# A change to a kernel

A Trainium2 kernel in raw Bass. Each change is traced through the code before it is run; then its result is given, and at the end why.

## The inputs

From the reference program:

~~~python
kernel_name = 'mk_decoder_preln_d4_seqx_r8_38d19d'
~~~

The reference program's inputs, by name, type and shape:

~~~text
x: float32 [32, 64, 256]
ctx_2048: float32 [32, 64, 256]
mask_Bx1xSxS_fk0: float32 [32, 1, 64, 64]
L0_attn_Wq: float32 [256, 256]
L0_attn_bq: float32 [256]
L0_attn_Wk: float32 [256, 256]
L0_attn_bk: float32 [256]
L0_attn_Wv: float32 [256, 256]
L0_attn_bv: float32 [256]
L0_attn_Wo: float32 [256, 256]
L0_attn_bo: float32 [256]
L0_xattn_w: float32 [256]
L0_xattn_u: float32 [256]
L0_ffn_w_gate: float32 [1024, 256]
L0_ffn_w_up: float32 [1024, 256]
L0_ffn_w_down: float32 [256, 1024]
L1_attn_wq: float32 [256, 256]
L1_attn_wk: float32 [256, 64]
L1_attn_wv: float32 [256, 64]
L1_attn_wo: float32 [256, 256]
L1_xattn_Wq: float32 [256, 256]
L1_xattn_Wg: float32 [256, 256]
L1_xattn_bg: float32 [256]
L1_xattn_Wkv: float32 [512, 256]
L1_xattn_Wo: float32 [256, 256]
L1_ffn_w1: float32 [704, 256]
L1_ffn_w2: float32 [704, 256]
L1_ffn_w3: float32 [256, 704]
L2_attn_Win: float32 [1024, 256]
L2_attn_Wconv: float32 [512, 1, 4]
L2_attn_bconv: float32 [512]
L2_attn_Wx: float32 [160, 512]
L2_attn_Wdt: float32 [512, 128]
L2_attn_bdt: float32 [512]
L2_attn_Wout: float32 [256, 512]
L2_attn_A_log: float32 [512, 16]
L2_attn_D: float32 [512]
L2_xattn_Wq: float32 [256, 256]
L2_xattn_Wk: float32 [256, 256]
L2_xattn_Wv: float32 [256, 256]
L2_xattn_Wo: float32 [256, 256]
L2_xattn_gate: float32 [1, 32, 1, 1]
L2_ffn_gate_W_packed: int32 [2048, 128]
L2_ffn_gate_scales: float32 [2048, 8]
L2_ffn_up_W_packed: int32 [2048, 128]
L2_ffn_up_scales: float32 [2048, 8]
L2_ffn_down_W_packed: int32 [256, 1024]
L2_ffn_down_scales: float32 [256, 64]
L3_attn_Wqkv: float32 [8192, 256]
L3_attn_Wz: float32 [4096, 256]
L3_attn_Wb: float32 [32, 256]
L3_attn_Wa: float32 [32, 256]
L3_attn_conv_w: float32 [8192, 4]
L3_attn_dt_bias: float32 [32]
L3_attn_A_log: float32 [32]
L3_attn_norm_w: float32 [128]
L3_attn_Wout: float32 [256, 4096]
L3_xattn_decay: float32 []
L3_xattn_W_in: float32 [256, 256]
L3_xattn_b_in: float32 [256]
L3_xattn_W_out: float32 [256, 256]
L3_xattn_b_out: float32 [256]
L3_xattn_gamma: float32 [256]
L3_xattn_beta: float32 [256]
L3_ffn_gate_w: float32 [256, 32]
L3_ffn_wg: float32 [32, 256, 96]
L3_ffn_wu: float32 [32, 256, 96]
L3_ffn_wd: float32 [32, 96, 256]
L3_ffn_sg: float32 [256, 192]
L3_ffn_su: float32 [256, 192]
L3_ffn_sd: float32 [192, 256]
~~~

## The kernel

This version passes the check below. Parts that the changes do not touch are left out, as marked.

~~~python
from contextlib import ExitStack
import numpy as np
import concourse.bass as bass
from concourse import mybir
F32 = mybir.dt.float32
BF16 = mybir.dt.bfloat16
I32 = mybir.dt.int32
ALU = mybir.AluOpType
ACT = mybir.ActivationFunctionType
AX = mybir.AxisListType
P = 128
B, S, D = 32, 64, 256
TOK = B * S
NT = TOK // P
# ... lines 15 to 17 left out
NCH = TOK // CH
TPC = CH // P
MAGIC = 12582912.0
LN_EPS = 1e-5
# ... lines 22 to 30 left out
class Scope:
    def __init__(self, nc, g, ctx, tag):
        self.nc, self.g, self.ctx, self.tag = nc, g, ctx, tag
    def sb(self, name, shape, dt=F32):
        return self.ctx.enter_context(self.nc.sbuf_tensor(f"{self.tag}_{name}", shape, dt))
# ... lines 36 to 41 left out
    def retire(self, sems):
        self.g.used = self.g.used + sems
class Core:
    pass
def load_resident(nc, g, x, ident):
    xv = x.rearrange("(t b) s d -> (b s) t d", b=BPT)
    with nc.Block() as block:
        @block.sync
        def _(sp):
            sp.dma_start(g.ident[:, :], ident).then_inc(g.x_loaded[0], 16)
            for i in range(NCH):
                sp.dma_start(g.X[:, i * TPC:(i + 1) * TPC, :], xv[:, i * TPC:(i + 1) * TPC, :]).then_inc(g.x_loaded[i], 16)
        @block.gpsimd
# ... lines 55 to 69 stand in the diff
        stats_ready, rstd_ready, nm_ready, xd_ready, xa_ready, t0_ready, t1_ready = g.norm_sems
        with nc.Block() as block:
            @block.sync
            def _(sp):
                for sem in used:
                    sp.sem_clear(sem)
                if early is not None:
                    early(sp)
            @block.vector
            def _(dve):
                def stats(i):
                    if awaited is not None:
                        dve.wait_ge(awaited[i], 32 if i == 0 else 16)
                    for t in range(i * TPC, (i + 1) * TPC):
                        dve.bn_stats(st[:, t, :], g.X[:, t, :])
                    dve.drain()
# ... lines 86 to 115 stand in the diff
                    act.activation(rs[:, tiles], mv[:, tiles, 1], ACT.Ln, bias=g.eps[:, 0:1])
                    act.drain()
# ... lines 118 to 137 stand in the diff
                    copy(i)
            @block.tensor
            def _(pe):
                for i in range(NCH if turned else 0):
                    pe.wait_ge(xd_ready, n0 + i + 1)
                    pe.wait_ge(xa_ready, n0 + i + 1)
                    for c in range(DC):
                        for j in range(TPC):
                            src = g.XN[:, i * TPC + j, c * P:(c + 1) * P] if step == 1 else g.XN[:, i * TPC + j, c::2]
                            mm = pe.transpose(pt[:, i, c, j * P:(j + 1) * P], src, g.ident[:, :])
                        mm.then_inc(t0_ready if c == 0 else t1_ready, 1)
def attention(nc, g, tag, norm, w, hd, scale, rope=False, bias=False, mask_dram=None, gate=None):
# ... lines 150 to 158 left out
    with ExitStack() as ctx:
# ... lines 160 to 183 left out
        rs = s.sb("rs", [P, DC, P])
# ... lines 185 to 194 left out
        def early(sp):
            for dst, name in consts:
                sp.dma_start(dst[tuple(slice(None) for _ in dst.shape)], w[name]).then_inc(w_loaded, 16)
# ... lines 198 to 221 left out
        with nc.Block() as block:
# ... lines 223 to 259 left out
            def _(pe):
# ... lines 261 to 393 left out
                schedule(first, tile)
                finish()
            @block.scalar
            def _(act):
                act.preload_act_table_set("natural_log_exp_and_others")
                act.wait_ge(w_loaded, nl)
                act.sem_inc(pm_free, 1)
                if gate is not None:
                    act.activation(tg[:, :], tg[:, :], ACT.Exp, scale=2.0).then_inc(tg_ready, 1)
# ... lines 403 to 415 left out
                def values(p):
                    take(act, v_ready)
                    act.sem_inc(xs_free, 1)
                    for u in range(2):
                        half = slice(u * S, (u + 1) * S)
# ... lines 421 to 427 left out
                def softmax(par, p, h):
                    sl = scale if mask_dram is None or p else 1.0
                    take(act, sub_ready)
                    act.activation(flat(sc[par][:, 2 * h:2 * h + 2, :]), flat(sc[par][:, 2 * h:2 * h + 2, :]), ACT.Exp, scale=sl)
# ... lines 432 to 436 left out
                def sums():
                    take(act, o_ready)
                    act.activation(flat(rs[:, :, :]), po[:, 1, :], ACT.Ln)
                    act.drain()
                    act.activation(flat(rs[:, :, :]), flat(rs[:, :, :]), ACT.Exp, scale=-1.0).then_inc(rs_ready, 1)
# ... lines 442 to 473 left out
            def _(dve):
# ... lines 475 to 501 left out
                def softmax(i, par, p, between=None):
# ... lines 503 to 505 left out
                    if p == 0:
                        m = causal[:, :] if mask_dram is None else flat(mall[:, i:i + 1, :])
                        for r in range(4):
                            if mask_dram is None:
                                dve.tensor_tensor(dst[:, r, :, :], src[:, r, :, :], bcm(m, nh), ALU.add)
                            else:
                                dve.scalar_tensor_tensor(dst[:, r, :, :], src[:, r, :, :], scale, bcm(m, nh), ALU.mult, ALU.add)
# ... lines 513 to 515 left out
                    for h in range(2):
                        if h and between is not None:
                            between()
                        for r in (2 * h, 2 * h + 1):
                            dve.tensor_reduce(mx[:, r, :], src[:, r, :, :], AX.X, ALU.max)
# ... lines 521 to 524 left out
                        for r in (2 * h, 2 * h + 1):
                            last = dve.scalar_tensor_tensor(dst[:, r, :, :], src[:, r, :, :], F32_MIN, bc(mx[:, r, :], S), ALU.max, ALU.subtract) \
                                if guard else dve.tensor_tensor(dst[:, r, :, :], src[:, r, :, :], bc(mx[:, r, :], S), ALU.subtract)
# ... lines 528 to 530 left out
                def divide(p):
                    take(dve, rs_ready)
                    ps = po[:, 0, :].rearrange("p (c t) -> p c t", c=DC)
                    if NP == 1:
                        dve.tensor_tensor(oT[:, :, :], ps, rs[:, :, :], ALU.mult).then_inc(oT_ready, 1)
                    elif p == 0:
                        dve.tensor_tensor(oa[:, :, :], ps, rs[:, :, :], ALU.mult)
                    else:
                        for c in range(DC):
                            dve.scalar_tensor_tensor(ob[:, c, :], ps[:, c, :], tg[:, c:c + 1], rs[:, c, :], ALU.mult, ALU.mult)
                        dve.drain()
                        dve.tensor_tensor(oT[:, :, :], oa[:, :, :], ob[:, :, :], ALU.add).then_inc(oT_ready, 1)
                    dve.drain().then_inc(po_free, 1)
# ... lines 544 to 549 stand in the diff
                    if NP == 1:
                        turned(1, 0)
# ... lines 552 to 578 left out
def l0_attn(nc, g, a):
    w = {"wqk": a["l0a_wqk"], "wrot": a["l0a_wrot"], "wv": a["l0a_wv"], "wo": a["l0a_wo"], "kmask": a["kmask16"],
         "osel": a["osel16"], "rope": a["rope16"], "bcol": a["l0a_bcol"], "bo": a["l0a_bo"], "causal": a["causal"]}
    attention(nc, g, "a0", "0a", w, hd=16, scale=16 ** -0.5, rope=True, bias=True)
def l1_attn(nc, g, a):
    w = {"wqk": a["l1a_wqk"], "wv": a["l1a_wv"], "wo": a["l1a_wo"], "kmask": a["kmask8"], "osel": a["osel8"],
         "causal": a["causal"]}
    attention(nc, g, "a1", "1a", w, hd=8, scale=8 ** -0.5)
# ... lines 587 to 591 left out
def l0_xattn(nc, g, a):
    with ExitStack() as ctx:
# ... lines 594 to 617 left out
        with nc.Block() as block:
            @block.vector
            def _(dve):
# ... lines 621 to 623 left out
                def maxima(c):
# ... lines 625 to 635 left out
                    dve.tensor_tensor(e2[c][:, :], k, om[c][:, :], ALU.subtract)
                    dve.wait_ge(prev_ready, c + 1)
                    dve.scalar_tensor_tensor(no[c][:, :], k, u, op[c][:, :], ALU.add, ALU.max)
                    dve.scalar_tensor_tensor(a2[c][:, :], op[c][:, :], w, om[c][:, :], ALU.add, ALU.subtract).then_inc(decay_ready, 1)
                    dve.drain()
                    dve.scalar_tensor_tensor(e1[c], k, u, no[c][:, :], ALU.add, ALU.subtract).then_inc(own_ready, 1)
                    dve.tensor_tensor(no[c][:, :], op[c][:, :], no[c][:, :], ALU.subtract).then_inc(prior_ready, 1)
# ... lines 643 to 663 left out
                def added(c):
                    for n in range(NCH):
                        dve.wait_ge(t_ready, c * NCH + n + 1)
                        xs = g.X[:, n * TPC:(n + 1) * TPC, c * P:(c + 1) * P]
# ... lines 668 to 673 left out
                quotient(1)
                added(0)
                added(1)
            @block.scalar
            def _(act):
                act.preload_act_table_set("natural_log_exp_and_others")
                def previous(c):
                    act.wait_ge(max_ready, c + 1)
                    act.activation(by_batch(op[c])[:, :, 1:S], by_batch(om[c])[:, :, 0:S - 1], ACT.Copy).then_inc(prev_ready, 1)
                def exponentials(c):
                    act.wait_ge(decay_ready, c + 1)
                    act.activation(a2[c][:, :], a2[c][:, :], ACT.Exp)
                    act.activation(e2[c][:, :], e2[c][:, :], ACT.Exp)
                    act.drain().then_inc(exp_ready, 1)
                    act.wait_ge(own_ready, c + 1)
                    act.activation(e1[c], e1[c], ACT.Exp)
                    act.wait_ge(prior_ready, c + 1)
                    act.activation(no[c][:, :], no[c][:, :], ACT.Exp)
                    act.drain().then_inc(exp1_ready, 1)
                def reciprocals(c):
                    act.wait_ge(den_ready, c + 1)
                    act.activation(om[c][:, :], om[c][:, :], ACT.Ln)
                    act.drain()
                    act.activation(om[c][:, :], om[c][:, :], ACT.Exp, scale=-1.0).then_inc(rcp_ready, 1)
# ... lines 698 to 711 left out
            def _(pe):
                for i in range(NCH):
                    pe.wait_ge(cx_loaded[i], 16)
                    for c in range(DC):
                        for j in range(TPC):
                            mm = pe.transpose(pt[:, c, i, j * P:(j + 1) * P], cx[i][:, j, c * P:(c + 1) * P], g.ident[:, :])
                        mm.then_inc(ct_ready, 1)
                for c in range(DC):
                    pe.wait_ge(yT_ready, c + 1)
                    for n in range(NCH):
                        for j in range(TPC):
                            t0 = n * CH + j * P
                            mm = pe.transpose(pt[:, c, n, j * P:(j + 1) * P], op[c][:, t0:t0 + P], g.ident[:, :])
                        mm.then_inc(t_ready, 1)
def bit_ffn(nc, g, tag, norm, wg_d, wu_d, wd_d, hidden, add_eps):
    HP = -(-hidden // (2 * P)) * 2 * P
    HC, HW = HP // P, HP // 2
    with ExitStack() as ctx:
# ... lines 730 to 760 left out
        py = s.ps("py", [P, D])
# ... lines 762 to 776 left out
        with nc.Block() as block:
            @block.vector
            def _(dve):
                dve.tensor_copy(identb[:, :], g.ident[:, :])
                dve.tensor_reduce(am[:, :], g.XN[:, :, :], AX.X, ALU.max, apply_absolute_value=True)
                dve.drain()
                scale_of(dve, sx[:, :], ix[:, :], am[:, :], 1 / 127).then_inc(ix_ready, 1)
                def quantised(t):
                    dve.wait_ge(xr_ready, t + 1)
                    dve.tensor_scalar(xq[:, t, :], xr[:, t, :], MAGIC, MAGIC, ALU.add, ALU.subtract).then_inc(xq_ready, 1)
# ... lines 787 to 792 left out
                def scales(t):
                    dve.drain()
                    dve.tensor_reduce(hm[:, t:t + 1], h[t % 2][:, :], AX.X, ALU.max, apply_absolute_value=True)
                    dve.drain()
                    scale_of(dve, sh[:, t:t + 1], ih[:, t:t + 1], hm[:, t:t + 1], 1 / 127).then_inc(ih_ready, 1)
                def rounded(t):
# ... lines 799 to 802 left out
                    dve.tensor_scalar(hq[t % 2][:, :], h[t % 2][:, :], MAGIC, MAGIC, ALU.add, ALU.subtract).then_inc(hq_ready, 1)
                def add(t):
# ... lines 805 to 810 stand in the diff
                    dve.wait_ge(w_loaded[k], 16)
                    last = dve.tensor_reduce(asum[:, k:k + 1], wf[k][:, :], AX.X, ALU.add, apply_absolute_value=True)
# ... lines 813 to 822 left out
                for k in range(2):
                    dve.tensor_scalar(wf[k][:, :], wf[k][:, :], -1.0, MAGIC, ALU.max, ALU.add)
                    dve.drain()
                    dve.tensor_scalar(wq[k][:, :], wf[k][:, :], MAGIC, None, ALU.subtract).then_inc(wq_ready, 1)
# ... lines 827 to 829 left out
                dve.tensor_scalar(wq[2][:, :], wf[2][:, :], MAGIC, MAGIC, ALU.add, ALU.subtract).then_inc(wq_ready, 1)
# ... lines 831 to 843 left out
            def _(act):
                act.preload_act_table_set("silu_and_others")
                def scaled_x(t):
                    act.activation(xr[:, t, :], g.XN[:, t, :], ACT.Copy, scale=ix[:, t:t + 1]).then_inc(xr_ready, 1)
# ... lines 848 to 852 left out
                def silu(t):
# ... lines 854 to 856 left out
                    act.activation(e[t % 2][:, :].rearrange("p (a b) -> p a b", a=2), pg[:, :, 0:HW], ACT.Silu,
                                   scale=gs[:, 0, t:t + 1]).then_inc(e_ready, 1)
                def scaled_h(t):
                    act.wait_ge(ih_ready, t + 1)
                    act.activation(h[t % 2][:, :], h[t % 2][:, :], ACT.Copy, scale=ih[:, t:t + 1]).then_inc(hs_ready, 1)
# ... lines 862 to 871 left out
                act.activation(wf[2][:, :], wf[2][:, :], ACT.Copy, scale=winv[:, 2:3]).then_inc(wd_scaled, 1)
                turned_x(1)
                silu(0)
                for t in range(NT):
# ... lines 876 to 881 left out
                    if t >= 1:
                        turned_h(t - 1)
                scaled_h(NT - 1)
                turned_h(NT - 1)
            @block.tensor
            def _(pe):
                def turn_x(t):
                    pe.wait_ge(xq_ready, t + 1)
                    if t:
# ... lines 891 to 952 left out
def l1_xattn(nc, g, a):
    EPS = 1e-6
    with ExitStack() as ctx:
# ... lines 956 to 963 left out
        def early(sp):
            for dst, n in loads:
                sp.dma_start(dst[tuple(slice(None) for _ in dst.shape)], a[n]).then_inc(w_loaded, 16)
# ... lines 967 to 980 left out
        py = s.ps("py", [P, 2, D])
# ... lines 982 to 990 left out
        with nc.Block() as block:
            @block.gpsimd
            def _(pool):
                for k in range(3):
                    last = pool.memset(vb[k][:, :, P:2 * P], 1.0)
                last.then_inc(ones_ready, 1)
            @block.tensor
            def _(pe):
                pe.wait_ge(w_loaded, nl)
                def job(n, kind, c):
# ... lines 1001 to 1004 left out
                    for kc in range(DC):
                        if kind == "K":
                            t0 = (n * TPC + c) * P
# ... lines 1008 to 1025 left out
                def attend(n, c):
# ... lines 1027 to 1030 left out
                    for j in range(TPC):
                        for b in range(BPT):
                            at = slice(j * P + b * S, j * P + (b + 1) * S)
# ... lines 1034 to 1036 left out
                def project(n, h):
# ... lines 1038 to 1041 left out
                    for k in range(2):
                        t0 = (2 * h + k) * P
                        for c in range(DC):
                            mm = pe.matmul(py[:, k, :], oT[n % 2][:, c, t0:t0 + P], wo[:, c, :], start=c == 0, stop=c == DC - 1)
                    mm.then_inc(y_ready, 1)
                for n in range(NCH + 1):
# ... lines 1048 to 1069 left out
                    if new:
                        job(n, "K", 3)
                        summary(n, 2)
                        summary(n, 3)
            @block.scalar
            def _(act):
                act.preload_act_table_set("natural_log_exp_and_others")
                act.wait_ge(bg_ready, 1)
                act.wait_ge(ones_ready, 1)
                def job(n, kind, c):
                    i = turn[n, (kind, c)]
                    bank = pr[i % 3]
                    act.wait_ge(job_ready, i + 1)
                    if kind == "G":
                        act.activation(eg[n % 2][:, c, :], bank[:, :], ACT.Exp, bias=bg[:, c:c + 1], scale=-1.0).then_inc(eg_ready, 1)
# ... lines 1085 to 1090 left out
                    act.activation(fe[f % 3][:, 0:w], bank[:, 0:w], ACT.Exp)
# ... lines 1092 to 1098 left out
                def inverse(n, c):
                    k = 2 * n + c
                    act.wait_ge(den_ready, k + 1)
                    act.activation(rc[c][:, :], rc[c][:, :], ACT.Ln)
                    act.drain()
                    act.activation(rc[c][:, :], rc[c][:, :], ACT.Exp, scale=-1.0).then_inc(rc_ready, 1)
# ... lines 1105 to 1122 left out
            def _(dve):
# ... lines 1124 to 1146 left out
                    dve.tensor_tensor(oT[n % 2][:, c, :], pn[:, :], rc[c][:, :], ALU.mult).then_inc(o_ready, 1)
                def add(n, h):
# ... lines 1149 to 1154 stand in the diff
                        features(n, "Q", 0)
                        features(n, "Q", 1)
# ... lines 1157 to 1181 left out
def l2_attn(nc, g, a):
    DI, N, K, R = 512, 16, 4, 128
# ... lines 1184 to 1187 left out
    with ExitStack() as ctx:
# ... lines 1189 to 1198 left out
        def early(sp):
            for dst, n in loads:
                sp.dma_start(dst[tuple(slice(None) for _ in dst.shape)], a[n]).then_inc(w_loaded, 16)
# ... lines 1202 to 1220 left out
        py = s.ps("py", [P, 2, CH])
# ... lines 1222 to 1287 left out
        with nc.Block() as block:
            @block.sync
            def _(sp):
                def store(q):
                    sp.wait_ge(bc_ready, q + 1)
                    for w in range(2):
                        sp.dma_start(bct[q % 2][:, w, :], bcs[w * N:(w + 1) * N, :]).then_inc(bc_stored, 16)
                store(0)
                for i in range(NU // 2):
                    q, n = i // (2 * N), i % N
                    if i % (2 * N) == 20 and q + 1 < NQ:
                        store(q + 1)
                    if i % (2 * N) == 0:
                        sp.wait_ge(bc_stored, 32 * (q + 1))
                    if i >= NB:
                        last = 2 * (i - NB) + 1
                        sp.wait_ge(ub_ready, last + 1)
                        sp.wait_ge(hc_ready, dve_count[last])
                        if pool_count[last]:
                            sp.wait_ge(hp_ready, pool_count[last])
                    sp.dma_start(bcn[i % NB][:, :, :], bct[q % 2][n:n + 1, :, :].broadcast_to([P, 2, CH])).then_inc(bcn_loaded[i % NB], 16)
            @block.tensor
            def _(pe):
                pe.wait_ge(w_loaded, nl)
                def job(q, j):
# ... lines 1313 to 1324 left out
                    elif kind == "X":
                        cs = slice(0, R) if c == 0 else slice(R, R + 2 * N)
# ... lines 1327 to 1351 left out
                        pe.wait_ge(skip_done, turn_ - 1)
                    pe.matmul(py[:, turn_ % 2, :], g.ident[:, :], src[:, :], start=n == 0, stop=n == N - 1).then_inc(add_done, 1)
                schedule(job, unit, lambda t: None, {})
            @block.scalar
            def _(act):
                act.preload_act_table_set("natural_log_exp_and_others")
                act.wait_ge(w_loaded, nl)
                act.activation(al[:, :, :], al[:, :, :], ACT.Exp).then_inc(a_exp, 1)
                def decay(u):
                    k, n, cc = split(u)
                    q, c = k // 2, k % 2 * 2 + cc
                    act.activation(nb(factor(u))[:, :, 1:S], nb(dt[q % 2][:, c, :])[:, :, 1:S], ACT.Exp,
                                   scale=al[:, n, c:c + 1]).then_inc(da_ready, 1)
                def job(q, j):
                    kind, c = j
                    if kind == "H":
                        out, free, uses = bank(q, j)
                        act.wait_ge(raw_ready, q * IC + c + 1)
                        act.activation(acc[:, c, :], out, ACT.Copy, scale=tap(K - 1, c)).then_inc(tap_ready, 1)
                    elif kind == "S":
# ... lines 1372 to 1374 left out
                        act.preload_act_table_set("silu_and_others")
                        if q:
                            act.activation(zs[(q - 1) % 2][:, :, :], zs[(q - 1) % 2][:, :, :], ACT.Silu).then_inc(zs_ready, 1)
                        if q < NQ:
                            if q >= 2:
                                act.wait_ge(skip_done, IC * (q - 1))
                            for k in range(IC):
                                act.wait_ge(conv_ready, q * IC + k + 1)
                                act.activation(hs[q % 2][:, k, :], acc[:, k, :], ACT.Silu, bias=tap(K, k)).then_inc(hs_ready, 1)
                        act.preload_act_table_set("natural_log_exp_and_others")
                    elif kind == "X":
# ... lines 1386 to 1394 left out
                    elif kind == "D":
                        out, free, uses = bank(q, j)
                        act.wait_ge(m_ready, q * IC + c + 1)
                        act.activation(sa[:, c % 2, :], out, ACT.Abs, bias=tap(K + 2, c))
# ... lines 1399 to 1401 left out
                        act.activation(sa[:, c % 2, :], sa[:, c % 2, :], ACT.Ln, bias=g.ones[:, 0:1]).then_inc(sp_ready, 1)
# ... lines 1403 to 1462 left out
            def _(dve):
# ... lines 1464 to 1471 left out
                def job(q, j):
# ... lines 1473 to 1494 left out
                    elif kind == "O":
                        out, free, uses = bank(q, j)
                        dve.wait_ge(o_ready, 2 * q + c + 1)
# ... lines 1498 to 1503 stand in the diff
                    dve.scalar_tensor_tensor(yy[:, c, :], hs[q % 2][:, c, :], tap(K + 3, c), py[:, t % 2, :], ALU.mult, ALU.add).then_inc(skip_done, 1)
# ... lines 1505 to 1523 left out
def l2_ffn(nc, g, a):
# ... lines 1525 to 1527 left out
    with ExitStack() as ctx:
# ... lines 1529 to 1552 left out
        py = s.ps("py", [P, 2, DC, CH])
# ... lines 1554 to 1562 left out
        before = [sum(u < k for u in units) for k in range(len(items) + 1)]
        turns = [k - before[k] for k in range(len(items) + 1)]
        flat3 = lambda t: t.rearrange("p a b c -> p (a b c)")
        with nc.Block() as block:
            @block.sync
            def _(sp):
                for b in range(2, NBLK):
                    sp.wait_ge(scaled, b - 1)
                    codes_in(sp, b)
            @block.tensor
            def _(pe):
# ... lines 1574 to 1587 left out
                def turn(k):
                    _, h, i = items[k]
                    pe.wait_ge(yt_ready, 2 * h + i + 1)
                    for half, bank in ((0, pg), (1, pu)):
                        for j in range(2):
                            for oc in range(DC):
                                t0 = (2 * half + j) * P
                                mm = pe.transpose(bank[:, k % 2, j * D + oc * P:j * D + (oc + 1) * P], yT[i][:, oc, t0:t0 + P], g.ident[:, :])
# ... lines 1596 to 1609 left out
            def _(act):
                act.preload_act_table_set("exp_and_others")
                def parts(b):
                    if b == 0:
                        act.wait_ge(cst_ready, 1)
                    act.wait_ge(code_ready, b + 1)
                    if b:
                        act.wait_ge(w_ready, b)
                    act.activation(t1[:, :], flat3(mi[:, :, :, :]), ACT.Identity, bias=cst[:, 0:1], scale=2.0).then_inc(part_ready, 1)
                    act.activation(flat3(sgn[:, :, :, :]), flat3(si[:, :, :, :]), ACT.Identity, bias=cst[:, 1:2], scale=-2.0).then_inc(sign_ready, 1)
                parts(0)
                for k, x in enumerate(items):
                    if x[0] == "U":
                        m = before[k] + 1
                        act.wait_ge(g_ready, m)
                        act.activation(sq[k % 2][:, :], pg[:, k % 2, :], ACT.Square).then_inc(sq_ready, 1)
                        act.wait_ge(z_ready, m)
                        act.activation(sq[k % 2][:, :], sq[k % 2][:, :], ACT.Tanh, scale=0.7978845608028654).then_inc(th_ready, 1)
                        _, h, b, i, n = x
                        if h == 0 and i == 0 and n == 0 and b + 1 < NBLK:
                            parts(b + 1)
                    else:
                        _, h, i = x
                        act.wait_ge(sum_done, before[k] - 2 * (1 - i))
                        act.activation(yT[i][:, :, :], py[:, i, :, :], ACT.Copy).then_inc(yt_ready, 1)
            @block.vector
            def _(dve):
                for c, v in enumerate((-8.0, 1.0)):
                    dve.memset(cst[:, c:c + 1], v)
                dve.drain().then_inc(cst_ready, 1)
# ... lines 1640 to 1679 left out
                for k, x in enumerate(items):
# ... lines 1681 to 1693 left out
                    else:
                        _, h, i = x
                        dve.wait_ge(tt_ready, turns[k] + 1)
                        for half, bank in ((0, pg), (1, pu)):
                            t0 = (2 * h + i) * TPC + 2 * half
# ... lines 1699 to 1704 stand in the diff
    NL = 6
    HB = S // 2
    NSTEP = NKH * NCH
    WC = DC * 4 * P
    OZ, OT = WC, WC + DC * 2 * P
    WALL = OT + 4 * K
    with ExitStack() as ctx:
# ... lines 1712 to 1721 left out
        def early(sp):
            for dst, n in loads:
                sp.dma_start(dst[tuple(slice(None) for _ in dst.shape)], a[n]).then_inc(c_loaded, 16)
# ... lines 1725 to 1761 left out
        cc = s.sb("cc", [P, NS])
# ... lines 1763 to 1798 left out
        with nc.Block() as block:
# ... lines 1800 to 1845 left out
            def _(pe):
# ... lines 1847 to 1866 left out
                def gate(i, half, bank):
                    wz = w[i // NCH % 2][:, OZ:OT].rearrange("p (c n) -> p c n", c=DC)
                    take(pe, raw_free)
                    for j in range(2):
                        t0 = (i % NCH * TPC + half * 2 + j) * P
# ... lines 1872 to 1917 left out
                def step(i):
# ... lines 1919 to 1966 left out
                    if new:
                        take(pe, silu_ready, 2)
                        for j in range(TPC):
                            for b in range(BPT):
                                t0 = j * P + b * S
# ... lines 1972 to 2011 left out
                schedule(step)
            @block.scalar
            def _(act):
                act.wait_ge(c_loaded, nl)
                act.preload_act_table_set("natural_log_exp_and_others")
                act.activation(rw[:, 1, :], rw[:, 1, :], ACT.Exp)
                take(act, ab_ready)
                act.activation(flat(ab), flat(po[:, :, :]), ACT.Copy)
                act.drain().then_inc(pre_ready, 1)
                take(act, dn_ready)
                act.activation(sp_, sp_, ACT.Exp)
                act.activation(bt[:, :, :], ab[:, :, H:2 * H], ACT.Exp, scale=-1.0)
                act.drain()
                act.activation(sp_, sp_, ACT.Ln, bias=g.ones[:, 0:1]).then_inc(pre_ready, 1)
                def tap(i, gi, bank):
                    take(act, p_ready)
                    act.activation(acc[:, gi, :], bank[:, :], ACT.Copy,
                                   scale=w[i // NCH % 2][:, OT + gi * K + K - 1:OT + gi * K + K]).then_inc(tap_ready, 1)
# ... lines 2030 to 2032 left out
                def copy_z(sign=1.0):
                    take(act, z_ready)
                    act.activation(zz[:, :], pm[:, 0, 0:NS * HB], ACT.Copy, scale=sign).then_inc(zz_ready, 1)
# ... lines 2036 to 2038 left out
                def decays(i):
                    take(act, gm_ready)
                    act.activation(ee[i % 2][:, :, :], gm[i % 2][:, :, :], ACT.Exp).then_inc(ee_ready, 1)
# ... lines 2042 to 2044 left out
                def step(i):
# ... lines 2046 to 2059 left out
                    if old:
# ... lines 2061 to 2063 left out
                        act.activation(fo[:, :], fo[:, :], ACT.Exp, scale=-0.5).then_inc(f_ready, 1)
# ... lines 2065 to 2155 left out
            def _(dve):
# ... lines 2157 to 2199 left out
                def step(i):
# ... lines 2201 to 2234 left out
                    if new:
# ... lines 2236 to 2238 left out
                        dve.tensor_reduce(rk[:, :], kd[:, :, :], AX.X, ALU.add)
# ... lines 2240 to 2263 left out
                        dve.transpose(XB[i % 2][:, 1, :], XB[i % 2][:, 0, :]).then_inc(xx_ready, 1)
                    if old:
# ... lines 2266 to 2271 stand in the diff
def l3_xattn(nc, g, a):
    with ExitStack() as ctx:
# ... lines 2274 to 2283 left out
        def early(sp):
            for dst, n in loads:
                sp.dma_start(dst[tuple(slice(None) for _ in dst.shape)], a[n]).then_inc(loaded, 16)
# ... lines 2287 to 2289 left out
        st = [s.sb(f"st{k}", [P, CH]) for k in range(2)]
# ... lines 2291 to 2293 left out
        mv = s.sb("mv", [P, NT, 2])
        rs = s.sb("rs", [P, NT])
        nm = s.sb("nm", [P, NT])
        pp = s.ps("pp", [P, NCH, CH])
        py = s.ps("py", [P, 2, TPC, D])
        (dexp, p_ready, xi_ready, scan_done, mr_ready, y_ready, y_done, stats_ready, rstd_ready, nm_ready, norm_ready, based,
         gained) = s.sem("dexp", "p_ready", "xi_ready", "scan_done", "mr_ready", "y_ready", "y_done", "stats_ready",
                         "rstd_ready", "nm_ready", "norm_ready", "based", "gained")
# ... lines 2302 to 2304 left out
        with nc.Block() as block:
            @block.tensor
            def _(pe):
                pe.wait_ge(loaded, nl)
                def chunk(n, oc):
                    k = n * DC + oc
                    if k >= NCH:
                        pe.wait_ge(xi_ready, k - NCH + 1)
                    for kc in range(DC):
                        mm = pe.matmul(pp[:, k % NCH, :], wi[:, kc, oc * P:(oc + 1) * P], g.CT[:, kc, n * CH:(n + 1) * CH],
                                       start=kc == 0, stop=kc == DC - 1)
                    mm.then_inc(p_ready, 1)
                def output(i):
                    pe.wait_ge(mr_ready, i + 1)
                    if i >= 2:
                        pe.wait_ge(y_done, i - 1)
                    for j in range(TPC):
                        for kc in range(DC):
                            pe.matmul(py[:, i % 2, j, :], mr[i % 2][:, kc, j * P:(j + 1) * P], wo[:, kc, :], start=kc == 0, stop=False)
                        mm = pe.matmul(py[:, i % 2, j, :], g.ones[0:1, :], bo[:, :], start=False, stop=True)
                    mm.then_inc(y_ready, 1)
                for n in range(NCH):
                    for oc in range(DC):
                        chunk(n, oc)
                    if n >= 1:
                        output(n - 1)
                output(NCH - 1)
            @block.scalar
            def _(act):
                act.preload_act_table_set("natural_log_exp_and_others")
                act.wait_ge(loaded, nl)
                act.activation(dec[:, :], dec[:, :], ACT.Exp, scale=-1.0).then_inc(dexp, 1)
                def inputs(n):
                    for oc in range(DC):
                        k = n * DC + oc
# ... lines 2340 to 2342 left out
                        act.activation(xi[k % 3][:, :], pp[:, k % NCH, :], ACT.Identity, bias=bi[:, oc:oc + 1]).then_inc(xi_ready, 1)
                def rstd(i):
                    tiles = slice(i * TPC, (i + 1) * TPC)
                    act.wait_ge(stats_ready, i + 1)
                    act.activation(rs[:, tiles], mv[:, tiles, 1], ACT.Ln, bias=g.eps[:, 0:1])
                    act.drain()
                    act.activation(rs[:, tiles], rs[:, tiles], ACT.Exp, scale=-0.5).then_inc(rstd_ready, 1)
                def normal(i):
                    act.wait_ge(nm_ready, i + 1)
                    for t in range(i * TPC, (i + 1) * TPC):
                        last = act.activation(g.XN[:, t, :], g.XN[:, t, :], ACT.Identity, bias=nm[:, t:t + 1], scale=rs[:, t:t + 1])
                    last.then_inc(norm_ready, 1)
                inputs(0)
                inputs(1)
                rstd(0)
                inputs(2)
                normal(0)
                rstd(1)
                inputs(3)
                normal(1)
                rstd(2)
                normal(2)
                rstd(3)
                normal(3)
            @block.gpsimd
            def _(pool):
                pool.wait_ge(loaded, nl)
                def based_on(i):
                    pool.tensor_tensor(group(g.X, i), group(g.X, i), bcm(gb[:, 1, :], TPC), ALU.add).then_inc(based, 1)
                def gain(i):
                    pool.wait_ge(norm_ready, i + 1)
                    pool.tensor_tensor(group(g.XN, i), group(g.XN, i), bcm(gb[:, 0, :], TPC), ALU.mult).then_inc(gained, 1)
                for i in range(NCH):
                    based_on(i)
                for i in range(NCH):
                    gain(i)
            @block.vector
            def _(dve):
# ... lines 2381 to 2390 left out
                def states(n):
                    for oc in range(DC):
                        k = n * DC + oc
                        dve.wait_ge(xi_ready, k + 1)
                        dve.tensor_tensor_scan(st[k % 2][:, :], kd[:, :], xi[k % 3][:, :], 0.0, ALU.mult, ALU.add).then_inc(scan_done, 1)
                        dve.drain()
                        dve.tensor_reduce(ms[:, oc, n * BC:(n + 1) * BC], by_batch(st[k % 2][:, :]), AX.X, ALU.add)
# ... lines 2398 to 2403 left out
                def stats(i):
                    dve.wait_ge(y_ready, i + 1)
                    dve.tensor_tensor(group(g.XN, i), group(g.XN, i), py[:, i % 2, :, :], ALU.add).then_inc(y_done, 1)
                    dve.drain()
                    for t in range(i * TPC, (i + 1) * TPC):
                        dve.bn_stats(bs[:, t, :], g.XN[:, t, :])
                    dve.drain()
                    for t in range(i * TPC, (i + 1) * TPC):
                        last = dve.bn_aggr(mv[:, t, :], bs[:, t, :])
                    last.then_inc(stats_ready, 1)
                def means(i):
                    tiles = slice(i * TPC, (i + 1) * TPC)
                    dve.wait_ge(rstd_ready, i + 1)
                    dve.scalar_tensor_tensor(nm[:, tiles], mv[:, tiles, 0], -1.0, rs[:, tiles], ALU.mult, ALU.mult).then_inc(nm_ready, 1)
                def added(i):
# ... lines 2419 to 2424 stand in the diff
                states(2)
                means(0)
                stats(1)
                states(3)
                means(1)
                stats(2)
                added(0)
                means(2)
                stats(3)
# ... lines 2434 to 2437 left out
def l3_ffn(nc, g, a):
# ... lines 2439 to 2442 left out
    with ExitStack() as ctx:
# ... lines 2444 to 2466 left out
        py = s.ps("py", [P, TPC, CH])
# ... lines 2468 to 2484 left out
        with nc.Block() as block:
            @block.sync
            def _(sp):
                sp.wait_ge(cT_ready, NCH)
                sp.dma_start(rows_, cwT[:, :]).then_inc(rows_stored, 16)
                sp.wait_ge(rows_stored, 16)
                def store(n):
                    sp.wait_ge(y_free, n + 2)
                    sp.dma_start(g.out[:, n * TPC:(n + 1) * TPC, :], g.X[:, n * TPC:(n + 1) * TPC, :]).then_inc(g.stored, 16)
                for j, (n, k) in enumerate(loads):
                    if j >= NCB:
                        sp.wait_ge(cb_free, j - NCB + 1)
                    if n and k == G // 2:
                        store(n - 1)
                    for lo, hi, e in parts(k):
                        src = a["moe_one"] if e is None else rows_[e:e + 1, n * CH:(n + 1) * CH]
                        sp.dma_start(cb[j % NCB][lo:hi, :], src.broadcast_to([hi - lo, CH])).then_inc(cb_loaded[j % NCB], 16)
                store(NCH - 1)
                sp.wait_ge(g.stored, 16 * NCH)
# ... lines 2504 to 2550 left out
            def _(act):
                act.wait_ge(sc_ready, 1)
                act.activation(sc[:, :, 0:E], py[:, 0, :].rearrange("p (t e) -> p t e", e=E), ACT.Exp, scale=-1.0)
                act.drain().then_inc(exp_ready, 1)
                act.preload_act_table_set("silu_and_others")
                def silu(m):
                    act.wait_ge(g_ready, m + 1)
                    if m >= 2:
                        act.wait_ge(hh_ready, m - 1)
                    act.activation(si[m % 2][:, :], pg[:, m % 2, :], ACT.Silu).then_inc(si_ready, 1)
                silu(0)
                silu(1)
                for n in range(NCH):
                    act.wait_ge(ct_ready, n + 1)
                    act.activation(cwT[:, n * CH:(n + 1) * CH], py[0:E, n, :], ACT.Copy).then_inc(cT_ready, 1)
                act.drain().then_inc(y_free, 1)
                for m in range(2, M):
                    silu(m)
            @block.gpsimd
            def _(pool):
                for j, (n, k) in enumerate(loads):
                    m = n * G + k
                    pool.wait_ge(hh_ready, m + 1)
                    pool.wait_ge(cb_loaded[j % NCB], want[n, k])
                    if m >= 3:
                        pool.wait_ge(y_ready, m - 2)
                    pool.tensor_tensor(hw[m % 3][:, :], hh[m % 3][:, :], cb[j % NCB][:, :], ALU.mult).then_inc(hw_ready, 1)
                    pool.drain().then_inc(cb_free, 1)
            @block.vector
            def _(dve):
# ... lines 2581 to 2600 left out
                dve.tensor_reduce(sm[:, :], sc[:, :, 0:E], AX.X, ALU.add)
# ... lines 2602 to 2607 left out
                def add(n):
                    dve.wait_ge(y_ready, (n + 1) * G)
                    for j in range(TPC):
                        t = n * TPC + j
                        last = dve.tensor_tensor(g.X[:, t, :], g.X[:, t, :], py[:, j, 0:D], ALU.add)
# ... lines 2613 to 2623 left out
LEVELS = [l0_attn, l0_xattn, l0_ffn, l1_attn, l1_xattn, l1_ffn, l2_attn, l2_xattn, l2_ffn, l3_attn, l3_xattn, l3_ffn]
STAGES = list(range(12))
# ... lines 2626 to 2637 stand in the diff
        g.stored = s.sem("stored")
        g.out = out.rearrange("(t b) s d -> (b s) t d", b=BPT)
        g.x_loaded = [s.sem(f"x{i}_loaded") for i in range(NCH)]
        g.awaited = g.x_loaded
        g.norm_sems = s.sem("stats_ready", "rstd_ready", "nm_ready", "xd_ready", "xa_ready", "t0_ready", "t1_ready")
# ... lines 2643 to 2646 left out
        if LEVELS.index(l3_ffn) not in STAGES:
            with nc.Block() as block:
                @block.sync
                def _(sp):
                    sp.dma_start(g.out, g.X[:, :, :]).then_inc(g.stored, 16)
                    sp.wait_ge(g.stored, 16)
        with nc.Block() as block:
            @block.sync
            def _(sp):
                for sem in g.used + [g.stored] + g.x_loaded + g.norm_sems:
                    sp.sem_clear(sem)
# ... lines 2658 to 2768 left out
~~~

## The check

Each version is built for the chip and then run in the instruction-level simulator with its race detector on. The run must end, and the outputs must be finite and agree with the reference within bounds. A version can fail by a data race, a semaphore race, a deadlock, NaN or inf, wrong values, a read of memory that it has not written, or a refusal by the build. The simulator fills memory that was never written with NaN and refuses most reads of bytes that still belong to an earlier tile.

## Change 1, to the kernel above

~~~diff
--- before.py
+++ after.py
@@ -55,15 +55,24 @@
         def _(pool):
             pool.memset(g.ones[:, :], 1.0)
             pool.memset(g.eps[:, :], LN_EPS)
+def row_stats(g, dve, tiles):
+    dve.drain()
+    for t in g.known[-1] if g.known else []:
+        dve.bn_aggr(g.mv[:, t, :], g.st[:, t, :])
+    for t in tiles:
+        dve.bn_stats(g.st[:, t, :], g.X[:, t, :])
+    g.known.append(list(tiles))
 def layer_norm(nc, g, tag, step=1, turned=True, early=None):
     awaited, g.awaited = g.awaited, None
+    known, g.known = g.known, []
+    assert not known or sorted(sum(known, [])) == list(range(NT))
     with ExitStack() as ctx:
         s = Scope(nc, g, ctx, f"ln{tag}")
         n0, n1 = g.norms * NCH, g.turns * NCH
         g.norms, g.turns = g.norms + 1, g.turns + (1 if turned else 0)
+        DT = 2 if known else 1
         used, g.used = g.used, []
-        st = s.sb("st", [P, NT, 6])
-        mv = s.sb("mv", [P, NT, 2])
+        st, mv = g.st, g.mv
         rs = s.sb("rs", [P, NT])
         nm = s.sb("nm", [P, NT])
         pt = s.ps("pt", [P, NCH, DC, CH])
@@ -86,30 +95,51 @@
                     for t in range(i * TPC, (i + 1) * TPC):
                         last = dve.bn_aggr(mv[:, t, :], st[:, t, :])
                     last.then_inc(stats_ready, 1)
+                def factors():
+                    for t in known[-1]:
+                        dve.bn_aggr(mv[:, t, :], st[:, t, :])
+                    dve.drain().then_inc(stats_ready, NCH)
+                    dve.wait_ge(rstd_ready, n0 + NCH)
+                    dve.scalar_tensor_tensor(nm[:, :], mv[:, :, 0], -1.0, rs[:, :], ALU.mult, ALU.mult)
+                    dve.drain().then_inc(nm_ready, NCH)
                 def normal(i):
-                    tiles, t = slice(i * TPC, (i + 1) * TPC), i * TPC
-                    dve.wait_ge(rstd_ready, n0 + i + 1)
-                    dve.scalar_tensor_tensor(nm[:, tiles], mv[:, tiles, 0], -1.0, rs[:, tiles], ALU.mult, ALU.mult).then_inc(nm_ready, 1)
-                    dve.tensor_scalar(g.XN[:, t, :], g.X[:, t, :], mv[:, t, 0:1], rs[:, t:t + 1],
-                                      ALU.subtract, ALU.mult).then_inc(xd_ready, 1)
+                    tiles, t0 = slice(i * TPC, (i + 1) * TPC), i * TPC
+                    if not known:
+                        dve.wait_ge(rstd_ready, n0 + i + 1)
+                        dve.scalar_tensor_tensor(nm[:, tiles], mv[:, tiles, 0], -1.0, rs[:, tiles], ALU.mult, ALU.mult).then_inc(nm_ready, 1)
+                    for t in range(t0, t0 + DT):
+                        last = dve.tensor_scalar(g.XN[:, t, :], g.X[:, t, :], mv[:, t, 0:1], rs[:, t:t + 1], ALU.subtract, ALU.mult)
+                    last.then_inc(xd_ready, 1)
                 def copy(i):
                     if turned:
                         dve.wait_ge(t1_ready, n1 + i + 1)
                         dve.tensor_copy(g.XT[:, 1, i * CH:(i + 1) * CH], pt[:, i, 1, :])
-                stats(0)
-                stats(1)
-                normal(0)
-                stats(2)
-                normal(1)
-                stats(3)
-                normal(2)
+                if known:
+                    factors()
+                    normal(0)
+                    normal(1)
+                    normal(2)
+                else:
+                    stats(0)
+                    stats(1)
+                    normal(0)
+                    stats(2)
+                    normal(1)
+                    stats(3)
+                    normal(2)
                 copy(0)
                 normal(3)
                 for i in range(1, NCH):
                     copy(i)
+            @block.gpsimd
+            def _(pool):
+                if known:
+                    pool.wait_ge(stats_ready, n0 + NCH)
+                    pool.tensor_scalar(rs[:, :], mv[:, :, 1], LN_EPS, -0.5, ALU.add, ALU.pow).then_inc(rstd_ready, NCH)
             @block.scalar
             def _(act):
-                act.preload_act_table_set("natural_log_exp_and_others")
+                if not known:
+                    act.preload_act_table_set("natural_log_exp_and_others")
                 def rstd(i):
                     tiles = slice(i * TPC, (i + 1) * TPC)
                     act.wait_ge(stats_ready, n0 + i + 1)
@@ -118,20 +148,25 @@
                     act.activation(rs[:, tiles], rs[:, tiles], ACT.Exp, scale=-0.5).then_inc(rstd_ready, 1)
                 def normal(i):
                     act.wait_ge(nm_ready, n0 + i + 1)
-                    for t in range(i * TPC + 1, (i + 1) * TPC):
+                    for t in range(i * TPC + DT, (i + 1) * TPC):
                         last = act.activation(g.XN[:, t, :], g.X[:, t, :], ACT.Identity, bias=nm[:, t:t + 1], scale=rs[:, t:t + 1])
                     last.then_inc(xa_ready, 1)
                 def copy(i):
                     if turned:
                         act.wait_ge(t0_ready, n1 + i + 1)
                         act.activation(g.XT[:, 0, i * CH:(i + 1) * CH], pt[:, i, 0, :], ACT.Copy)
-                rstd(0)
-                rstd(1)
-                normal(0)
-                rstd(2)
-                normal(1)
-                rstd(3)
-                normal(2)
+                if known:
+                    normal(0)
+                    normal(1)
+                    normal(2)
+                else:
+                    rstd(0)
+                    rstd(1)
+                    normal(0)
+                    rstd(2)
+                    normal(1)
+                    rstd(3)
+                    normal(2)
                 copy(0)
                 normal(3)
                 for i in range(1, NCH):
@@ -544,6 +579,7 @@
                 def finish(i):
                     take(dve, y_ready)
                     dve.tensor_tensor(flat(g.X[:, i:i + 1, :]), flat(g.X[:, i:i + 1, :]), pm[:, 0:D], ALU.add).then_inc(pm_free, 1)
+                    row_stats(g, dve, [i])
                 def first():
                     turned(0, 0)
                     turned(0, 1)
@@ -805,6 +841,7 @@
                     dve.wait_ge(y_ready, t + 1)
                     x = tile_of(g.X, t)
                     dve.scalar_tensor_tensor(x, py[:, :], ys[:, t:t + 1], x, ALU.mult, ALU.add).then_inc(y_added, 1)
+                    row_stats(g, dve, [t])
                 for t in range(4):
                     quantised(t)
                 for k in range(3):
@@ -1149,6 +1186,7 @@
                     dve.wait_ge(y_ready, 2 * n + h + 1)
                     t = n * TPC + 2 * h
                     dve.tensor_tensor(g.X[:, t:t + 2, :], g.X[:, t:t + 2, :], py[:, :, :], ALU.add).then_inc(y_added, 1)
+                    row_stats(g, dve, [t, t + 1])
                 for n in range(NCH + 1):
                     new, old = n < NCH, n >= 1
                     if new:
@@ -1498,6 +1536,7 @@
                         x0 = q * TPC + 2 * c
                         xv = g.X[:, x0:x0 + 2, :]
                         dve.tensor_tensor(xv, xv, out.rearrange("p (k d) -> p k d", d=D), ALU.add).then_inc(free, 1)
+                        row_stats(g, dve, [x0, x0 + 1])
                 def skip(t):
                     q, c = t // IC, t % IC
                     dve.wait_ge(add_done, (t // 2 * N + N - 1) * 2 + t % 2 + 1)
@@ -1699,6 +1738,7 @@
                             xv = g.X[:, t0:t0 + 2, :]
                             last = dve.tensor_tensor(xv, xv, bank[:, k % 2, :].rearrange("p (j d) -> p j d", d=D), ALU.add)
                         last.then_inc(done, 1)
+                        row_stats(g, dve, range((2 * h + i) * TPC, (2 * h + i + 1) * TPC))
 def l3_attn(nc, g, a):
     NKH, K, H = 16, 4, 32
     NS = TPC * 2
@@ -2266,6 +2306,8 @@
                         take(dve, y_ready)
                         xv = g.X[:, o % NCH * TPC:(o % NCH + 1) * TPC, :]
                         dve.tensor_tensor(xv, xv, po[:, :, :].rearrange("p a (n d) -> p (a n) d", d=D), ALU.add).then_inc(y_added, 1)
+                        if o // NCH == NKH - 1:
+                            row_stats(g, dve, range(o % NCH * TPC, (o % NCH + 1) * TPC))
                         if o % NCH == NCH - 1:
                             dve.sem_inc(wo_free, 1)
                 schedule(step)
@@ -2419,6 +2461,7 @@
                     dve.wait_ge(based, i + 1)
                     dve.wait_ge(gained, i + 1)
                     dve.tensor_tensor(group(g.X, i), group(g.X, i), group(g.XN, i), ALU.add)
+                    row_stats(g, dve, range(i * TPC, (i + 1) * TPC))
                 states(0)
                 states(1)
                 stats(0)
@@ -2626,12 +2669,14 @@
 def build_program(nc, a, out):
     with ExitStack() as ctx:
         g = Core()
-        g.used, g.norms, g.turns = [], 0, 0
+        g.used, g.norms, g.turns, g.known = [], 0, 0, []
         s = Scope(nc, g, ctx, "core")
         g.X = s.sb("X", [P, NT, D])
         g.XN = s.sb("XN", [P, NT, D])
         g.XT = s.sb("XT", [P, DC, TOK])
         g.CT = s.sb("CT", [P, DC, TOK])
+        g.st = s.sb("st", [P, NT, 6])
+        g.mv = s.sb("mv", [P, NT, 2])
         g.ident = s.sb("ident", [P, P])
         g.ones = s.sb("ones", [P, P])
         g.eps = s.sb("eps", [P, 1])
~~~

### Trace

1. Hunks in diff order.
 - `row_stats` is new: a DVE drain, `bn_aggr` of the previous group, `bn_stats` of the present one, and an append to `g.known`.
 - `layer_norm` takes `known`, asserts that it covers the tiles, sets `DT`, and uses `g.st`/`g.mv` in place of scoped buffers.
 - DVE side of the norm: `factors()`; `normal` handles `DT` tiles; stats calls are skipped when known.
 - New Pool stream: writes `rs` by add and pow, and raises `rstd_ready` by NCH.
 - ACT side: the preload is conditional, `normal` starts at `i * TPC + DT`, and rstd calls are skipped when known.
 - `row_stats` calls in attention `finish`, `bit_ffn` `add`, `l1_xattn` `add`, `l2_attn` "O", `l2_ffn` turn, `l3_attn` (last head only) and `l3_xattn` `added`.
 - `build_program`: `g.known`, `g.st` [128,16,6], `g.mv` [128,16,2].

2. Sizes. TOK = 2048 and NT = 16. `pt` [P, NCH, DC, CH] holds 2·2048 fp32 = 16 KiB, all of PSUM. CH's line is left out; CH = 512 fits the use of 512-column banks, giving NCH = 4 and TPC = 4. With `DT = 2`, DVE takes tiles 4i and 4i+1 and ACT takes 4i+2 and 4i+3. With `DT = 1` the split is 1 and 3, as before. No tile is missed or doubled, and `last` is bound in both loops.

3. Does `row_stats` read unfinished bytes? Take attention, i = 0: the add writes `g.X` tile 0, `dve.drain()` follows, no aggregation, then `bn_stats` to st[0]. At i = 1: add, drain, `bn_aggr(mv[0], st[0])`, `bn_stats` of tile 1. The drain at i = 1 lies between the st[0] write and its read, and between the X write and its read. The Trainium skill warns that the automatic flush does not protect a same-engine read-after-write; the explicit drain here does the job. At i = 15, tile 14 is aggregated and tile 15 is left to `factors()`.

4. Is the final group ordered before `factors()`? Its `bn_stats` has no drain after it, and `factors` starts with `bn_aggr(mv[:, t, :], st[:, t, :])`. A block boundary lies between. In the printed code `pool.memset(g.eps...)` in one block is read by ACT in the next with no semaphore, and `stats` with `awaited` None reads `g.X` that an earlier block's DVE add wrote. The boundary therefore orders accesses across engines as well as on one. The read is ordered.

5. Semaphores in the known path, base n0 = 4·(norms so far). At entry stats, rstd, nm, xd and xa all equal n0, since each earlier norm adds 4 to each. `dve.drain().then_inc(stats_ready, NCH)` gives n0+4, which Pool awaits. Pool raises `rstd_ready` to n0+4, which DVE awaits. DVE computes `nm`, drains, and raises `nm_ready` to n0+4. ACT's waits n0+1 to n0+4 are all met by that one increment. The chain DVE, Pool, DVE, ACT has no cycle. `xd_ready` and `xa_ready` rise by one per chunk, ending at n0+4 as PE expects.

6. Can a wait be met by different increments? Each of stats, rstd and nm gets one increment in the known path, and the next norm's increments are behind block boundaries. In the unknown path ACT alone raises rstd. No mixing occurs within one norm.

7. Is an increment of 4 on a compute instruction legal? The skill speaks of compute semaphores going by 1, beside DMA's 16. The printed compute increments are all 1. `then_inc(sem, value)` takes a value, and nothing printed shows a refusal. This stays a small residual risk.

8. Cross-engine reads of `rs`. Pool writes all 16 columns; DVE reads after `wait_ge(rstd_ready, n0 + NCH)`; ACT reads after `nm_ready`, which DVE raised after that wait. ACT also reads `nm` after DVE's drain. `mv[:, t, 0:1]` is read by DVE after the drain in `factors`. All ordered.

9. Pool operands: `rs` and `mv` are SBUF, fp32, with no PSUM operand. The op pair is `ALU.add, ALU.pow` with immediates: (var + 1e-5)^-0.5, with a nonnegative base, so no NaN. The Trainium skill does not list which ALU ops Pool takes; it describes Pool as software kernels. A refusal is possible but not shown.

10. Removed preload. In the known path ACT runs only Identity and Copy; the skill puts copy and identity in every set as filler. Does a later level rely on the norm's load? `l3_ffn` runs `ACT.Exp` before its own preload. Before it, `l3_xattn` preloads `natural_log_exp_and_others`, and the norm between adds no other function, so Exp is present. `l2_ffn`, `l3_attn`, `l1_xattn` and attention preload for themselves.

11. Coverage of tiles.
 - `l1_xattn`: t = 4n + 2h for h 0, 1: pairs 0-1, 2-3, up to 14-15.
 - `l2_attn`: x0 = 4q + 2c, the same pairs.
 - `l2_ffn`: (2h+i)·4, four tiles, called after both halves are added.
 - `l3_attn`: only where `o // NCH == NKH - 1`, o = 60 to 63, groups 0 to 3, after the last head's add.
 - `l3_xattn`: four groups by i.
 Any repeat would trip the assertion, and nothing printed repeats one.

12. Does another engine change X after the statistics? `l3_xattn` Pool's `based_on(i)` writes X, but `added` waits `based >= i + 1` and `gained >= i + 1` first. The other printed adds are DVE's own. In `l3_attn` earlier heads' adds precede the last one on the same queue.

13. Stale statistics: `l0_xattn` changes X in `added` and has no `row_stats`. Suspicion: does the FFN norm then use the attention's numbers? If the cross-attention's own norm runs first, `known, g.known = g.known, []` empties the list, and the FFN norm takes the full `stats` path. That call would be in lines 594 to 617, left out. Its PE stream has no projection, so a value depending on the decoder rows would come through XT or XN, which fits a norm being called there. No printed line shows a bypass. For `l3_xattn`, `group(g.XN, i)` is read and added to, so XN needs a fresh norm there; without that norm the build assertion would meet 32 entries.

14. Mixed use of `g.st`/`g.mv`: `l3_xattn` has local `st` and `mv`, while `row_stats` names `g.st` and `g.mv`, so they stay apart. During a level, DVE alone touches the global pair. In a norm, Pool reads `mv` after DVE's last write to it.

15. Space: st 384 B plus mv 128 B per partition become permanent, 512 B. The total cannot be formed from the printed lines; the growth is small.

16. Forecast. No fault is established. The riskiest new access is Pool's `rs` write read by ACT without its own wait on `rstd_ready`; `dve.wait_ge(rstd_ready, n0 + NCH)` followed by `dve.drain().then_inc(nm_ready, NCH)` closes it. Residual doubts are the Pool pow, the increment by 4 and the unseen norm call in `l0_xattn`. A pass is expected.

Verdict before the run: it passes the check (chance of passing: 80 in 100).

### Result

The version was refused by the build.

~~~text
AssertionError: tensor_scalar on nc.gpsimd: op0=add and op1=pow must each be one of bypass, add, subtract, mult, max, min, is_equal, is_gt, is_ge, is_le, is_lt, the Pool engine's TENSOR_SCALAR op set (neuron-cc: NCC_IXCG966 "Instruction engine check failed (Pool)"; a bit-vector op pair is a Vector-engine-only form there, NCC_IBIR766). not_equal and the bit-vector ops run on nc.vector.tensor_scalar; divide, pow, mod and abs_max on neither engine's tensor_scalar
  line 2691, in build_program: level(nc, g, a)
  line 642, in l0_xattn: layer_norm(nc, g, "0x", early=early)
  line 134, in layer_norm: @block.gpsimd
  line 138, in _: pool.tensor_scalar(rs[:, :], mv[:, :, 1], LN_EPS, -0.5, ALU.add, ALU.pow).then_inc(rstd_ready, NCH)
~~~

## Trying a fix

The message refuses `pool.tensor_scalar(rs[:, :], mv[:, :, 1], LN_EPS, -0.5, ALU.add, ALU.pow)` at its line 138: `add` is in the Pool op set, `pow` is in neither engine's. Its line 642 shows `l0_xattn` calling `layer_norm`. `l0_attn` has just filled `g.known` through `row_stats`, so this is the first norm with `known` true. Change 1 brought the line in. Step 9 raised the doubt without settling it. The repair must supply (var + eps)^-0.5 in `rs` and raise `rstd_ready` by NCH. Moving `pow` to DVE would be refused too. ACT already computes it by Ln, drain and Exp in `rstd`; doing so over all columns keeps the early statistics, but likely needs the table preload in both paths. No other printed line uses `pow`.

~~~diff
--- before.py
+++ after.py
@@ -132,13 +132,7 @@
                 for i in range(1, NCH):
                     copy(i)
-            @block.gpsimd
-            def _(pool):
-                if known:
-                    pool.wait_ge(stats_ready, n0 + NCH)
-                    pool.tensor_scalar(rs[:, :], mv[:, :, 1], LN_EPS, -0.5, ALU.add, ALU.pow).then_inc(rstd_ready, NCH)
             @block.scalar
             def _(act):
-                if not known:
-                    act.preload_act_table_set("natural_log_exp_and_others")
+                act.preload_act_table_set("natural_log_exp_and_others")
                 def rstd(i):
                     tiles = slice(i * TPC, (i + 1) * TPC)
@@ -157,4 +151,9 @@
                         act.activation(g.XT[:, 0, i * CH:(i + 1) * CH], pt[:, i, 0, :], ACT.Copy)
                 if known:
+                    act.wait_ge(stats_ready, n0 + NCH)
+                    act.activation(rs[:, :], mv[:, :, 1], ACT.Ln, bias=g.eps[:, 0:1])
+                    act.drain()
+                    act.activation(rs[:, :], rs[:, :], ACT.Exp, scale=-0.5)
+                    act.drain().then_inc(rstd_ready, NCH)
                     normal(0)
                     normal(1)
~~~

No `pow` remains, and both functions are ones this norm already runs. DVE drains `mv` and raises `stats_ready` to n0+4; ACT writes `rs`, drains and raises `rstd_ready` to n0+4; DVE then raises `nm_ready`. That chain has no cycle and the counts are unchanged. The DVE stream, with its increments of NCH on drains, was traced before the refusal. What stays open is the 512 permanent bytes in later levels and a fault the early stop hid. Chance of passing: 84 in 100.

The patched version passed the check.

The pass confirms that the refusal is gone and that the check finds no other fault in the patched version; it was not run on a chip. The patch cures the fault for the check. It gives up the Pool stream and the skipped preload. "needs the table preload in both paths" is too strong: the Trainium skill on ScalarE says that the compiler back end places needed loads. Calling the printed `rstd(i)` for each chunk is another possible repair, which was not run.

## Why change 1 failed

The deciding rule is the checker's, stated in its message: both ops of a `tensor_scalar` on `nc.gpsimd` have to be in the Pool set. Before the change the reciprocal root ran on ScalarE through `ACT.Ln` and `ACT.Exp`, so the rule did not apply to it. Operands, shapes and semaphores play no part.

On a chip. The build refuses this version, so no program exists and nothing reaches a chip.

The trace in hindsight. Step 9 went wrong. It checked memory, dtype and the sign of the base, then left the refusal as "possible but not shown", and step 16 forecast a pass with pow as a residual doubt. That assumed an op is accepted unless a printed line refuses it.

The printed code gave a warning: this is its only `ALU.pow`, every printed Pool `tensor_tensor` uses `ALU.mult` or `ALU.add`, and the old reciprocal root went through `ACT.Ln` and `ACT.Exp`. That suggests the risk; the exact op set is the checker's rule.

Step 7's doubt about increments of NCH is settled for drains in this check: the patched version keeps `dve.drain().then_inc(stats_ready, NCH)` and puts `.then_inc(rstd_ready, NCH)` on an ACT drain. No run shows an increment of NCH accepted on a Pool instruction. Step 13's inference that `l0_xattn` calls a norm is confirmed by the call stack.

To carry over. When a change moves arithmetic to GPSIMD's `tensor_scalar`, check each of the two ALU ops against the Pool op set in the message, where `pow` is absent, besides memory and dtype. The message refuses `pow` in VectorE's `tensor_scalar` as well, so the same look is due there. An op that the printed kernel uses nowhere else deserves more weight than a residual doubt.
